# A change to a kernel

A Trainium2 kernel in Tile for eight cores. Each change is traced through the code before it is run; then its result is given, and at the end why.

## The inputs

From the reference program:

~~~python
kernel_name = 'mk_seq_postln_d1_jaxref_r8_bfee4a'
_drawn_inputs = setup_float32
def setup_float32(seed: int=0):
    np.random.seed(seed)
    _w = jnp.asarray
    def _L0_attn_setup():
        import jax, jax.numpy as jnp
        import numpy as np
        B, L, D, H = (2, 256, 128, 16)
        C = D // H
        SCALE = 1.0 / np.sqrt(D).astype(np.float32)
        key = jax.random.key(0)
        ks = jax.random.split(key, 5)
        return {'x': jax.random.normal(ks[0], (B, L, D), dtype=jnp.float32), 'w_qkv': jax.random.normal(ks[1], (3 * D, D), dtype=jnp.float32) * (1.0 / np.sqrt(D)), 'b_qkv': jax.random.normal(ks[2], (3 * D,), dtype=jnp.float32) * 0.02, 'w_o': jax.random.normal(ks[3], (D, D), dtype=jnp.float32) * (1.0 / np.sqrt(D)), 'b_o': jax.random.normal(ks[4], (D,), dtype=jnp.float32) * 0.02}
    _L0_attn_in = _L0_attn_setup()
    def _L0_ffn_setup():
        import jax, jax.numpy as jnp
        import numpy as np
        NUM_EXPERTS = 8
        N_EMBD = 128
        D_FF = 4 * N_EMBD
        B, S = (4, 256)
        key = jax.random.key(0)
        ks = jax.random.split(key, 6)
        x = jax.random.normal(ks[0], (B, S, N_EMBD), dtype=jnp.float32)
        gate_w = jax.random.normal(ks[1], (N_EMBD, NUM_EXPERTS), dtype=jnp.float32) * 0.02
        w1 = jax.random.normal(ks[2], (NUM_EXPERTS, N_EMBD, D_FF), dtype=jnp.float32) * 0.02
        b1 = jnp.zeros((NUM_EXPERTS, D_FF), dtype=jnp.float32)
        w2 = jax.random.normal(ks[3], (NUM_EXPERTS, D_FF, N_EMBD), dtype=jnp.float32) * 0.02
        b2 = jnp.zeros((NUM_EXPERTS, N_EMBD), dtype=jnp.float32)
        return {'x': x, 'gate_w': gate_w, 'w1': w1, 'b1': b1, 'w2': w2, 'b2': b2}
    _L0_ffn_in = _L0_ffn_setup()
    _d = {'L0_attn_x': _L0_attn_in['x'], 'L0_attn_w_qkv': _L0_attn_in['w_qkv'], 'L0_attn_b_qkv': _L0_attn_in['b_qkv'], 'L0_attn_w_o': _L0_attn_in['w_o'], 'L0_attn_b_o': _L0_attn_in['b_o'], 'L0_ffn_gate_w': _L0_ffn_in['gate_w'], 'L0_ffn_w1': _L0_ffn_in['w1'], 'L0_ffn_b1': _L0_ffn_in['b1'], 'L0_ffn_w2': _L0_ffn_in['w2'], 'L0_ffn_b2': _L0_ffn_in['b2']}
    _x0 = _d['L0_attn_x']
    _d['L0_attn_x'] = jax.random.normal(jax.random.fold_in(jax.random.key(0), 1), (8, 512, 128), dtype=_x0.dtype)
    del _x0
    return _d
def setup_float32(seed=0):
    import zlib
    import numpy as np
    out = dict(_drawn_inputs(seed))
    spreads = {'L0_ffn_b1': (0.0, 0.8), 'L0_ffn_b2': (0.0, 0.477)}
    factors = {'L0_attn_b_qkv': 4.89,
     'L0_attn_b_o': 5.421,
     'L0_ffn_gate_w': 3.068,
     'L0_ffn_w1': 6.179,
     'L0_ffn_w2': 5.617}
    for name, (base, spread) in spreads.items():
        noise = np.random.default_rng([zlib.crc32(name.encode()), seed]).standard_normal(out[name].shape)
        drawn = base * np.exp(spread * noise) if base else spread * noise
        out[name] = jnp.asarray(drawn.astype(out[name].dtype))
    for name, factor in factors.items():
        out[name] = (out[name] * factor).astype(out[name].dtype)
    return out
def setup_inputs():
    return {k: jnp.asarray(v).astype(jnp.bfloat16) for k, v in setup_float32(0).items()}
~~~

## The kernel

This version passes the check below. Parts that the changes do not touch are left out, as marked.

~~~python
import numpy as np
import concourse.bass as bass
import concourse.tile as tile
from concourse import mybir
from concourse.libnrt import get_dma_mask_from_physical, PhysicalAddress, ArmIdentity
BF = mybir.dt.bfloat16
F16 = mybir.dt.float16
F32 = mybir.dt.float32
I32 = mybir.dt.int32
U32 = mybir.dt.uint32
AF = mybir.ActivationFunctionType
OP = mybir.AluOpType
AX = mybir.AxisListType
ET = mybir.EngineType
SCALE = float(1.0 / np.sqrt(128.0))
EPS = 1e-5
CAP = 96
NS = 3
SAFE = 36.0
def input_shard_spec():
    return {"L0_attn_x": (("core_a", "core_b", "hbm"), None, None)}
def phys_of(arm, logical):
    for k in range(128):
        a = ArmIdentity(arm.node_id_4 * 128 + k, n=512 if arm.node_id_4 else 128)
        if a.logical == logical:
            return k
    raise AssertionError
def kernel(tc, ins, outs):
    nc = tc.nc
    out = outs[0]
    x = ins["L0_attn_x"]
    wqkv, bqkv = ins["L0_attn_w_qkv"], ins["L0_attn_b_qkv"]
    wo, bo = ins["L0_attn_w_o"], ins["L0_attn_b_o"]
    gw, w1, b1, w2, b2 = (ins["L0_ffn_" + k] for k in ("gate_w", "w1", "b1", "w2", "b2"))
    ar = np.arange(128)
    cf = np.zeros((128, 3 * 128 + 4 + 8 + 8), np.float32)
    cf[:, 0:128] = np.eye(128)
    cf[:, 128:256] = ar[:, None] < ar[None, :]
    cf[:, 256:384] = (ar[:, None] // 8) == (ar[None, :] // 8)
    for i in range(4):
        cf[:, 384 + i] = ((ar // 8) % 4 == i)
    for e in range(8):
        cf[:, 388 + e] = ar + CAP * e
        cf[0, 396 + e] = CAP * e
    cf_d = nc.inline_tensor(cf, name="constf")
    from contextlib import ExitStack
    with ExitStack() as st:
        P1 = st.enter_context(tc.tile_pool(name="p1", bufs=1))
# ... lines 49 to 56 stand in the diff
        x_sb = T([128, 4, 128], BF, "x_sb")
        nc.sync.dma_start(out=x_sb[:], in_=x[0].rearrange("(p t) d -> p t d", p=128))
        wq_sb = T([128, 3, 128], BF, "wq_sb")
        nc.scalar.dma_start(out=wq_sb[:], in_=wqkv[:, :].rearrange("(t p) d -> p t d", p=128))
        bq_sb = T([128, 3], BF, "bq_sb")
        nc.sync.dma_start(out=bq_sb[:], in_=bqkv[:].rearrange("(t p) -> p t", p=128))
        cst = T([128, 404], F32, "cst")
        nc.sync.dma_start(out=cst[:], in_=cf_d[:, :])
        wo_sb = T([128, 128], BF, "wo_sb")
        nc.sync.dma_start(out=wo_sb[:], in_=wo[:, :])
        gw_sb = T([128, 8], BF, "gw_sb")
        nc.sync.dma_start(out=gw_sb[:], in_=gw[:, :])
        w1_sb = T([128, 8, 512], BF, "w1_sb")
        nc.sync.dma_start(out=w1_sb[:], in_=w1[:, :, :].rearrange("e p f -> p e f"))
        bo_sb = T([128, 1], BF, "bo_sb")
        nc.sync.dma_start(out=bo_sb[:], in_=bo[:].rearrange("(e o) -> e o", o=1))
        b1r = T([128, 8, 512], BF, "b1r")
        w2_sb = T([128, 8, 4, 128], BF, "w2_sb")
# ... lines 75 to 118 stand in the diff
                nc.tensor.transpose(ps[:, n * 128:(n + 1) * 128], s, idb[:])
            copy(dst, ps[:, 0:128 * len(srcs)])
        xT = T([128, 512], BF, "xT")
        wT = T([128, 384], BF, "wT")
# ... lines 123 to 142 stand in the diff
                sl = slice(mc * 128, (mc + 1) * 128)
                nc.tensor.matmul(psv[:, sl], lhsT=xT[:, sl], rhs=wT[:, 256:384], start=True, stop=True)
            for i in range(4):
                src = psv[:].rearrange("p (m j c) -> p m j c", m=4, j=4)[:, :, :, 8 * i:8 * i + 8]
                dst = vz[:, i].rearrange("p m (j c) -> p m j c", j=4)[:, :, :, 8 * i:8 * i + 8]
                nc.vector.tensor_copy(dst, src)
                if i < 3:
                    nc.vector.tensor_scalar(kTm[:, i + 1, :], kT[:], cst[:, 385 + i:386 + i], None, op0=OP.mult)
        WG = T([128, 136], BF, "WG")
        WGl = T([128, 8], BF, "WGl")
        XG = T([128, 136], BF, "XG")
        brow = T([128, 136], BF, "brow")
        csn = T([128, 8], F32, "csn")
        trib = T([128, 128], BF, "trib")
# ... lines 157 to 179 stand in the diff
            nc.tensor.matmul(psg[:, 0:8], lhsT=wo_sb[:], rhs=gw_sb[:], start=True, stop=True)
            nc.tensor.matmul(psg[:, 8:16], lhsT=onesb[:], rhs=gw_sb[:], start=True, stop=True)
            nc.vector.tensor_copy(WG[:, 128:136], psg[:, 0:8])
            nc.vector.tensor_tensor(WGl[:], psg[:, 0:8], WG[:, 128:136], op=OP.subtract)
            nc.vector.tensor_scalar(csn[:], psg[:, 8:16], -1.0, None, op0=OP.mult)
        def derived_b():
            psb = psM.tile([1, 136], F32, name="ps_br", tag="m")
            kw = dict(skip_group_check=True)
            nc.tensor.matmul(psb[:, 0:128], lhsT=bo_sb[:], rhs=idb[:], start=True, stop=False, **kw)
            nc.tensor.matmul(psb[:, 128:136], lhsT=bo_sb[:], rhs=gw_sb[:], start=False, stop=False, **kw)
            nc.tensor.matmul(psb[:, 128:136], lhsT=bq_sb[:, 2:3], rhs=WGl[:], start=False, stop=False, **kw)
            nc.tensor.matmul(psb[:], lhsT=bq_sb[:, 2:3], rhs=WG[:], start=False, stop=True, **kw)
            nc.vector.tensor_copy(brow[0:1, :], psb[:])
            nc.vector.tensor_tensor(brow[32:33, :], psb[:], brow[0:1, :], op=OP.subtract)
        def guard(n):
            ps = psM.tile([128, 512], F32, name="ps_bd", tag="m")
            nc.tensor.matmul(ps[:], lhsT=blkb[:], rhs=sq[:, n, :], start=True, stop=True)
            nc.vector.tensor_reduce(mm[:, n:n + 1], ps[:], axis=AX.X, op=OP.max)
# ... lines 198 to 206 stand in the diff
            ps = psM.tile([128, 512], F32, name="ps_w1", tag="m")
            nc.tensor.matmul(ps[:], lhsT=nones[:], rhs=w1_sb[:, e, :], start=True, stop=False)
            nc.tensor.matmul(ps[:], lhsT=onr128[:], rhs=b1r[:, e, :], start=False, stop=True)
            return ps
# ... lines 211 to 220 stand in the diff
        def qk(u):
            c, i, jp = u // 8, (u // 2) % 4, u % 2
            S = psS.tile([128, 2, 512], F32, name="S")
            for mc in range(4):
                for hh in range(2):
                    r = slice(32 * (2 * jp + hh), 32 * (2 * jp + hh) + 32)
                    nc.tensor.matmul(S[:, hh, mc * 128:(mc + 1) * 128], lhsT=kTm[r, i, mc * 128:(mc + 1) * 128],
                                     rhs=qT[r, c * 128:(c + 1) * 128], start=True, stop=True,
                                     tile_position=(32 * (2 * jp + hh), 0))
            pt = PP.tile([128, 2, 512], BF, name="pt")
            nc.scalar.activation(pt[:], S[:], AF.Exp, scale=SCALE)
            return pt
        def av(nd, i, pts):
            kw = dict(skip_group_check=True)
            if i == 0:
                for j in range(4):
                    r = slice(32 * j, 32 * j + 32)
                    nc.tensor.matmul(nd[r, 0:256], lhsT=z32[:, 0:32], rhs=z32[:, 0:256], start=True, stop=False,
                                     tile_position=(0, 32 * j), **kw)
            for mc in range(4):
                for dn in range(2):
                    for j in range(4):
                        r = slice(32 * j, 32 * j + 32)
                        nc.tensor.matmul(nd[r, dn * 128:(dn + 1) * 128],
                                         lhsT=onz[:, i, :] if dn else vz[:, i, mc, r],
                                         rhs=pts[j // 2][:, j % 2, mc * 128:(mc + 1) * 128], start=False, stop=False,
                                         tile_position=(0, 32 * j), **kw)
            if i == 3:
                for j in range(4):
                    r = slice(32 * j, 32 * j + 32)
                    nc.tensor.matmul(nd[r, 0:256], lhsT=z32[:, 0:32], rhs=z32[:, 0:256], start=False, stop=True,
                                     tile_position=(0, 32 * j), **kw)
        def norm(t, nd, fast):
            rc = PW.tile([128, 128], F32, name="rc")
            if fast:
                lg = PW.tile([128, 128], F32, name="lg")
                nc.scalar.activation(lg[:], nd[:, 128:256], AF.Ln)
                nc.scalar.activation(rc[:], lg[:], AF.Exp, scale=-1.0)
            else:
                nc.vector.reciprocal(rc[:], nd[:, 128:256])
            nc.vector.tensor_tensor(headsT[:, t * 128:(t + 1) * 128], nd[:, 0:128], rc[:], op=OP.mult)
        def z_mm(t, xt=None, ht=None):
            sl = slice(t * 128, (t + 1) * 128)
            xt = xT[:, sl] if xt is None else xt
            ht = headsT[:, sl] if ht is None else ht
            pz = psM.tile([128, 136], F32, name="ps_z", tag="m")
            kw = dict(skip_group_check=True)
            nc.tensor.matmul(pz[:], lhsT=xt, rhs=XG[:], start=True, stop=False, **kw)
            nc.tensor.matmul(pz[:], lhsT=onr[:], rhs=brow[:], start=False, stop=False, **kw)
            nc.tensor.matmul(pz[:, 128:136], lhsT=ht, rhs=WGl[:], start=False, stop=False, **kw)
            nc.tensor.matmul(pz[:], lhsT=ht, rhs=WG[:], start=False, stop=True, **kw)
            return pz
        def ln_stats(src):
            bs = PW.tile([128, 6], F32, name="bs")
            nc.vector.bn_stats(bs[:], src)
            mv = PW.tile([128, 2], F32, name="mv")
            nc.vector.bn_aggr(mv[:], bs[:])
            ve = PW.tile([128, 1], F32, name="ve")
            nc.vector.tensor_scalar(ve[:], mv[:, 1:2], EPS, None, op0=OP.add)
            rs = PW.tile([128, 1], F32, name="rs")
            nc.gpsimd.tensor_tensor(rs[:], ve[:], mhalf[:], op=OP.pow)
            return mv, rs
        def onehot(t, pz, mv):
            L = PW.tile([128, 8], F32, name="L")
            nc.vector.scalar_tensor_tensor(L[:], csn[:], mv[:, 0:1], pz[:, 128:136], op0=OP.mult, op1=OP.add)
            mx = PW.tile([128, 8], F32, name="mx")
            nc.vector.max(mx[:], L[:])
            ix = PW.tile([128, 8], U32, name="ix")
# ... lines 289 to 291 left out
            nc.vector.tensor_scalar(oh[:, t, :], iota8[:], ixf[:], None, op0=OP.is_equal)
            return L, mx
        def x1_out(t, pz, mv, rs, which):
            dst = x1b if which == 0 else x1
            nc.vector.tensor_scalar(dst[:, t, :], pz[:, 0:128], mv[:, 0:1], rs[:], op0=OP.subtract, op1=OP.mult)
        def prob_pow(L, mx, rs):
            Ls = PW.tile([128, 8], F32, name="Ls")
            nc.vector.tensor_scalar(Ls[:], L[:], mx[:, 0:1], rs[:], op0=OP.subtract, op1=OP.mult)
            ex = PW.tile([128, 8], F32, name="ex")
            nc.gpsimd.tensor_tensor(ex[:], ebase[:], Ls[:], op=OP.pow)
            return ex
        def prob_sum(t, ex):
            sm = PW.tile([128, 1], F32, name="sm")
            nc.vector.reduce_sum(sm[:], ex[:], axis=AX.X)
            nc.vector.reciprocal(pw_[:, t:t + 1], sm[:])
        def post_dve(t, pz):
            mv, rs = ln_stats(pz[:, 0:128])
            L, mx = onehot(t, pz, mv)
            x1_out(t, pz, mv, rs, 0)
            x1_out(t, pz, mv, rs, 1)
            return prob_pow(L, mx, rs)
        def rank_mm(t):
            pk = psM.tile([128, 8], F32, name="ps_k", tag="m")
            nc.tensor.matmul(pk[:], lhsT=onr[:], rhs=baser[:], start=True, stop=False)
            for tt in range(t):
                nc.tensor.matmul(pk[:], lhsT=onesb[:], rhs=oh[:, tt, :], start=False, stop=False)
            nc.tensor.matmul(pk[:], lhsT=trib[:], rhs=oh[:, t, :], start=False, stop=True)
            return pk
        def rank_dve(t, pk):
            jk = PW.tile([128, 8], F32, name="jk")
            pos = PW.tile([128, 1], F32, name="pos")
            nc.vector.scalar_tensor_tensor(jk[:], pk[:], 1.0, oh[:, t, :], op0=OP.mult, op1=OP.mult, accum_out=pos[:])
            nc.vector.tensor_scalar(perm[:, t, :], iosl[:], pos[:], None, op0=OP.is_equal)
            dp = PW.tile([128, 128], F16, name="dp")
            nc.vector.tensor_scalar(dp[:], id16[:], pos[:], None, op0=OP.mult)
            return dp
        def pos_bc(t, dp):
            pp = psM.tile([128, 128], F32, name="ps_p", tag="m")
# ... lines 330 to 337 stand in the diff
        def gather_mm(h):
            ps = psM.tile([128, H], F32, name="ps_g", tag="m")
            for t in range(NS):
                nc.tensor.matmul(ps[:], lhsT=x1b[:, t, :], rhs=perm[:, t, h * H:(h + 1) * H],
                                 start=(t == 0), stop=(t == NS - 1))
            return ps
        def gather_ev(h, ps):
            nc.vector.tensor_scalar(xs[:, h * H:(h + 1) * H], ps[:], 1.0, None, op0=OP.add)
        def overflow():
# ... lines 347 to 357 stand in the diff
            for k in range(2):
                e = 2 * e2 + k
                for c in range(4):
                    nc.tensor.matmul(S[:, k, c * CAP:(c + 1) * CAP], lhsT=w1p[:, e, c * 128:(c + 1) * 128],
                                     rhs=xs[:, e * CAP:(e + 1) * CAP], start=True, stop=True)
            nc.scalar.activation(hs[:, 2 * e2:2 * e2 + 2].rearrange("p a b c -> p a (b c)"), S[:, :, 0:4 * CAP], AF.Gelu)
        ysb = T([128, 8, 128], BF, "ysb")
        def ffn2_sparse_mm(ps, h, ks):
            for k in ks:
                e = 4 * h + k
                for c in range(4):
                    nc.tensor.matmul(ps[0:CAP, k, :], lhsT=hs[:, e, c, :], rhs=w2_sb[:, e, c, :],
                                     start=(c == 0), stop=(c == 3))
        def ffn2_sparse_ev(ps, h):
            nc.vector.tensor_tensor(ysb[0:CAP, 4 * h:4 * h + 4, :], ps[0:CAP], b2bc[0:CAP, 4 * h:4 * h + 4, :], op=OP.add)
        def combine_mm(t):
            ps = psN.tile([128, 128], F32, name="ps_cb", tag="nd")
            for e in range(8):
                nc.tensor.matmul(ps[:], lhsT=permT[0:CAP, e, t * 128:(t + 1) * 128], rhs=ysb[0:CAP, e, :],
                                 start=(e == 0), stop=(e == 7))
            return ps
        def combine_acc(t, ps):
            a = PW.tile([128, 128], F32, name="acc_s")
            nc.vector.scalar_tensor_tensor(a[:], ps[:], pw_[:, t:t + 1], x1[:, t, :], op0=OP.mult, op1=OP.add)
            return a
        def final_out(dst, a, mv, rs):
            nc.vector.tensor_scalar(dst, a[:], mv[:, 0:1], rs[:], op0=OP.subtract, op1=OP.mult)
        x1T = T([128, 128], BF, "x1T")
        def x1_transpose(t):
            ps = psM.tile([128, 128], BF, name="ps_xt", tag="m")
            nc.tensor.transpose(ps[:], x1b[:, t, :], idb[:])
            nc.vector.tensor_scalar(x1T[:], ps[:], 1.0, None, op0=OP.add)
        def ffn1_dense(e2):
            S = psS.tile([128, 2, 512], F32, name="S")
            for k in range(2):
                e = e2 * 2 + k
                for c in range(4):
                    nc.tensor.matmul(S[:, k, c * 128:(c + 1) * 128], lhsT=w1p[:, e, c * 128:(c + 1) * 128],
                                     rhs=x1T[:], start=True, stop=True)
            h = PP.tile([128, 2, 512], BF, name="pt")
            nc.scalar.activation(h[:], S[:], AF.Gelu)
            return h
        def dense_init(t):
            G = PW.tile([128, 8], F32, name="G")
            nc.vector.tensor_scalar(G[:], oh[:, t, :], pw_[:, t:t + 1], None, op0=OP.mult)
            psg = psM.tile([8, 128], F32, name="ps_gt", tag="m")
            nc.tensor.transpose(psg[:], G[:], cst[:, 0:128])
            GT = PW.tile([8, 128], BF, name="GT")
            nc.vector.tensor_copy(GT[:], psg[:])
            psb = psM.tile([128, 128], F32, name="ps_b", tag="m")
            nc.tensor.matmul(psb[:], lhsT=GT[:], rhs=b2_sb[:], start=True, stop=True)
# ... lines 409 to 431 stand in the diff
                    d0 = 32 * j + 8 * i
                    S = psS.tile([128, 2, 512], F32, name="S")
                    nc.tensor.matmul(S[:, 0, :], lhsT=qf[r, :], rhs=kTm[r, i, :], start=True, stop=True,
                                     tile_position=(32 * j, 0))
                    m = PW.tile([128, 1], F32, name="em")
                    nc.vector.reduce_max(m[:], S[:, 0, :], axis=AX.X)
                    nm = PW.tile([128, 1], F32, name="enm")
                    nc.vector.tensor_scalar(nm[:], m[:], -SCALE, None, op0=OP.mult)
                    pe = PP.tile([128, 2, 512], BF, name="pt")
                    dn = PW.tile([128, 1], F32, name="edn")
                    nc.scalar.activation(pe[:, 0, :], S[:, 0, :], AF.Exp, bias=nm[:], scale=SCALE, accum_out=dn[:])
                    rd = PW.tile([128, 1], F32, name="erd")
                    nc.vector.reciprocal(rd[:], dn[:])
                    nc.vector.tensor_scalar(pe[:, 0, :], pe[:, 0, :], rd[:], None, op0=OP.mult)
                    pst = psM.tile([128, 512], BF, name="ps_et", tag="m")
                    for mc in range(4):
                        nc.tensor.transpose(pst[:, mc * 128:(mc + 1) * 128], pe[:, 0, mc * 128:(mc + 1) * 128], idb[:])
                    nc.vector.tensor_copy(pe[:, 1, :], pst[:])
                    for mc in range(4):
                        nc.tensor.matmul(ph[:, d0:d0 + 8], lhsT=pe[:, 1, mc * 128:(mc + 1) * 128],
                                         rhs=vz[:, i, mc, d0:d0 + 8], start=(mc == 0), stop=(mc == 3))
            hb = PW.tile([128, 128], BF, name="hb")
# ... lines 454 to 500 stand in the diff
                    dp[c] = rank_dve(c, pk)
                if c >= 0 and i == 2:
                    pos_bc(c, dp[c])
# ... lines 504 to 573 stand in the diff
~~~

## The check

Each version is built for the chip and then run in the instruction-level simulator with its race detector on. The run must end, and the outputs must be finite and agree with the reference within bounds. A version can fail by a data race, a semaphore race, a deadlock, NaN or inf, wrong values, a read of memory that it has not written, or a refusal by the build. The simulator fills memory that was never written with NaN and refuses most reads of bytes that still belong to an earlier tile. Tile gives a tile its slot at its first write; tiles of one tag take their slots in the order in which the code first writes them, while other ready work may be reordered; a deadlock over slots is found when the kernel is built.

## Change 1, to the kernel above

~~~diff
--- before.py
+++ after.py
@@ -49,8 +49,8 @@
         PW = st.enter_context(tc.tile_pool(name="pw", bufs=3))
         PP = st.enter_context(tc.tile_pool(name="pp", bufs=6))
         psS = st.enter_context(tc.tile_pool(name="psS", bufs=2, space=bass.MemoryType.PSUM))
-        psN = st.enter_context(tc.tile_pool(name="psN", bufs=2, space=bass.MemoryType.PSUM))
-        psM = st.enter_context(tc.tile_pool(name="psM", bufs=2, space=bass.MemoryType.PSUM))
+        psN = st.enter_context(tc.tile_pool(name="psN", bufs=1, space=bass.MemoryType.PSUM))
+        psM = st.enter_context(tc.tile_pool(name="psM", bufs=3, space=bass.MemoryType.PSUM))
         nc.scalar.preload_act_table_set("natural_log_exp_and_others")
         def T(shape, dt, name):
             return P1.tile(shape, dt, name=name)
@@ -75,44 +75,22 @@
         b2_sb = T([8, 128], BF, "b2_sb")
         b2bc = T([128, 8, 128], BF, "b2bc")
         iof = T([128, 128], F32, "iof")
-        nc.gpsimd.iota(iof[:], pattern=[[1, 128]], base=0, channel_multiplier=-1, allow_small_or_imprecise_dtypes=True)
         idb = T([128, 128], BF, "idb")
         z32 = T([128, 512], BF, "z32")
-        nc.vector.memset(z32[:], 0.0)
-        nc.vector.tensor_scalar(idb[:], iof[:], 0.0, None, op0=OP.is_equal)
         onz = T([128, 4, 32], BF, "onz")
-        nc.vector.memset(onz[:], 0.0)
-        for i in range(4):
-            nc.vector.memset(onz[:, i, 8 * i:8 * i + 8], 1.0)
         vz = T([128, 4, 4, 128], BF, "vz")
-        nc.gpsimd.memset(vz[:].rearrange("p a b c -> p (a b c)").bitcast(U32), 0)
-        nc.gpsimd.memset(b1r[:].rearrange("p a b -> p (a b)").bitcast(U32), 0)
-        nc.sync.dma_start(out=b1r[0:1], in_=b1[:, :].rearrange("(o e) f -> o e f", o=1))
-        nc.sync.dma_start(out=w2_sb[:], in_=w2[:, :, :].rearrange("e (c p) d -> p e c d", p=128))
-        nc.sync.dma_start(out=b2_sb[:], in_=b2[:, :])
-        nc.sync.dma_start(out=b2bc[:], in_=b2[:, :].rearrange("(o e) d -> o e d", o=1).broadcast_to([128, 8, 128]))
         nones = T([128, 128], BF, "nones")
-        nc.vector.memset(nones[:], -1.0 / 128)
         onr128 = T([128, 128], BF, "onr128")
-        nc.vector.memset(onr128[:], 0.0)
-        nc.vector.memset(onr128[0:1, :], 1.0 / 128)
         mhalf = T([128, 1], F32, "mhalf")
-        nc.vector.memset(mhalf[:], -0.5)
         ebase = T([128, 8], F32, "ebase")
-        nc.vector.memset(ebase[:], float(np.e))
         onesb = T([128, 128], BF, "onesb")
-        nc.vector.memset(onesb[:], 1.0)
         ones16 = T([128, 128], F16, "ones16")
-        nc.vector.memset(ones16[:], 1.0)
         onr = T([128, 128], BF, "onr")
-        nc.vector.memset(onr[:], 0.0)
-        nc.vector.memset(onr[0:1, :], 1.0)
-        nc.vector.memset(onr[32:33, :], 1.0)
         iota8 = T([128, 8], F32, "iota8")
-        nc.gpsimd.iota(iota8[:], pattern=[[1, 8]], base=0, channel_multiplier=0, allow_small_or_imprecise_dtypes=True)
         iosl = T([128, 8 * CAP], F16, "iosl")
-        nc.gpsimd.iota(iosl[:], pattern=[[1, 8 * CAP]], base=0, channel_multiplier=0, allow_small_or_imprecise_dtypes=True)
-        land = T([128, 8, 4, 128], BF, "land")
+        landA = T([128, 8, NS, 128], BF, "landA")
+        landB = T([128, 8, 128], BF, "landB")
+        bqf = T([128, 3], F32, "bqf")
         def transp(dst, srcs, copy):
             ps = psM.tile([128, 512], BF, name="ps_t", tag="m")
             for n, s in enumerate(srcs):
@@ -123,20 +101,46 @@
         qT = T([128, 512], BF, "qT")
         kT = T([128, 512], BF, "kT")
         kTm = T([128, 4, 512], BF, "kTm")
-        bqf = T([128, 3], F32, "bqf")
         def proj(k):
             ps = psM.tile([128, 512], F32, name="ps_q", tag="m")
             nc.tensor.matmul(ps[:], lhsT=wT[:, k * 128:(k + 1) * 128], rhs=xT[:], start=True, stop=True)
             return ps
-        with tc.manual_schedule(engines={ET.Activation, ET.PE, ET.DVE}):
-            nc.vector.tensor_copy(bqf[:], bq_sb[:])
+        with tc.manual_schedule(engines={ET.Activation, ET.PE, ET.DVE, ET.Pool}):
+            nc.gpsimd.iota(iof[:], pattern=[[1, 128]], base=0, channel_multiplier=-1, allow_small_or_imprecise_dtypes=True)
+            nc.vector.memset(z32[:], 0.0)
+            nc.vector.tensor_scalar(idb[:], iof[:], 0.0, None, op0=OP.is_equal)
+            warm = psS.tile([128, 2, 512], F32, name="S")
+            for k in range(8):
+                nc.tensor.matmul(warm[:, k % 2, :], lhsT=z32[:, 0:128], rhs=z32[:], start=True, stop=True)
+            nc.gpsimd.memset(vz[:].rearrange("p a b c -> p (a b c)").bitcast(U32), 0)
+            nc.gpsimd.tensor_copy(bqf[:], bq_sb[:])
+            nc.vector.memset(onz[:], 0.0)
+            for i in range(4):
+                nc.vector.memset(onz[:, i, 8 * i:8 * i + 8], 1.0)
+            nc.vector.memset(nones[:], -1.0 / 128)
+            nc.vector.memset(onr128[:], 0.0)
+            nc.vector.memset(onr128[0:1, :], 1.0 / 128)
+            nc.vector.memset(mhalf[:], -0.5)
+            nc.vector.memset(ebase[:], float(np.e))
+            nc.vector.memset(onesb[:], 1.0)
+            nc.vector.memset(ones16[:], 1.0)
+            nc.vector.memset(onr[:], 0.0)
+            nc.vector.memset(onr[0:1, :], 1.0)
+            nc.vector.memset(onr[32:33, :], 1.0)
             transp(xT[:], [x_sb[:, t, :] for t in range(4)], nc.vector.tensor_copy)
-            transp(wT[:], [wq_sb[:, t, :] for t in range(3)], nc.scalar.copy)
+            transp(wT[:, 128:256], [wq_sb[:, 1, :]], nc.scalar.copy)
+            transp(wT[:, 0:128], [wq_sb[:, 0, :]], nc.scalar.copy)
             psk = proj(1)
             psq = proj(0)
+            nc.vector.tensor_scalar(kTm[:, 0, :], psk[:], bqf[:, 1:2], cst[:, 384:385], op0=OP.add, op1=OP.mult)
             nc.scalar.activation(qT[:], psq[:], AF.Identity, bias=bqf[:, 0:1])
             nc.scalar.activation(kT[:], psk[:], AF.Identity, bias=bqf[:, 1:2])
-            nc.vector.tensor_scalar(kTm[:, 0, :], psk[:], bqf[:, 1:2], cst[:, 384:385], op0=OP.add, op1=OP.mult)
+            transp(wT[:, 256:384], [wq_sb[:, 2, :]], nc.vector.tensor_copy)
+            nc.gpsimd.memset(b1r[:].rearrange("p a b -> p (a b)").bitcast(U32), 0)
+        nc.sync.dma_start(out=w2_sb[:], in_=w2[:, :, :].rearrange("e (c p) d -> p e c d", p=128))
+        nc.sync.dma_start(out=b2_sb[:], in_=b2[:, :])
+        nc.sync.dma_start(out=b2bc[:], in_=b2[:, :].rearrange("(o e) d -> o e d", o=1).broadcast_to([128, 8, 128]))
+        nc.sync.dma_start(out=b1r[0:1], in_=b1[:, :].rearrange("(o e) f -> o e f", o=1))
         def v_proj():
             psv = psM.tile([128, 512], F32, name="ps_v", tag="m")
             for mc in range(4):
@@ -157,23 +161,28 @@
         blkb = T([128, 128], BF, "blkb")
         id16 = T([128, 128], F16, "id16")
         baser = T([128, 8], BF, "baser")
-        flag = T([1, 1], I32, "flag")
-        fb = T([1, 1], F32, "fb")
+        flag = T([128, 1], I32, "flag")
+        fmask = T([128, 64], U32, "fmask")
+        yoX = T([128, 4, 128], BF, "yoX")
+        fb = T([128, 1], F32, "fb")
         w1p = T([128, 8, 512], BF, "w1p")
         sq = T([128, 2, 512], BF, "sq")
         mm = T([128, 2], F32, "mm")
-        bd = T([128, 1], BF, "bd")
+        bd = T([128, 1], F32, "bd")
         def pool_consts():
+            nc.gpsimd.tensor_copy(blkb[:], cst[:, 256:384])
+            nc.gpsimd.tensor_tensor(sq[:, 0, :], qT[:], qT[:], op=OP.mult)
+            nc.gpsimd.tensor_tensor(sq[:, 1, :], kT[:], kT[:], op=OP.mult)
+            nc.gpsimd.memset(brow[:], 0.0)
             nc.gpsimd.tensor_scalar(XG[:, 0:128], cst[:, 0:128], 2.0, None, op0=OP.mult)
             nc.gpsimd.tensor_scalar(XG[:, 128:136], gw_sb[:], 2.0, None, op0=OP.mult)
-            nc.gpsimd.memset(brow[:], 0.0)
+            nc.gpsimd.iota(iota8[:], pattern=[[1, 8]], base=0, channel_multiplier=0, allow_small_or_imprecise_dtypes=True)
+            nc.gpsimd.iota(iosl[:], pattern=[[1, 8 * CAP]], base=0, channel_multiplier=0, allow_small_or_imprecise_dtypes=True)
             nc.gpsimd.tensor_copy(trib[:], cst[:, 128:256])
             nc.gpsimd.tensor_copy(baser[:], cst[:, 396:404])
             nc.gpsimd.tensor_copy(id16[:], cst[:, 0:128])
-            nc.gpsimd.tensor_copy(blkb[:], cst[:, 256:384])
-            nc.gpsimd.tensor_tensor(sq[:, 0, :], qT[:], qT[:], op=OP.mult)
-            nc.gpsimd.tensor_tensor(sq[:, 1, :], kT[:], kT[:], op=OP.mult)
-            nc.gpsimd.memset(land[:].rearrange("p a b c -> p (a b c)").bitcast(U32), 0)
+            nc.gpsimd.memset(landA[:].rearrange("p a b c -> p (a b c)").bitcast(U32), 0)
+            nc.gpsimd.memset(landB[:].rearrange("p a b -> p (a b)").bitcast(U32), 0)
         def derived_a():
             transp(WG[:, 0:128], [wo_sb[:]], nc.vector.tensor_copy)
             psg = psM.tile([128, 16], F32, name="ps_wg", tag="m")
@@ -198,9 +207,11 @@
             if n == 1:
                 nc.vector.tensor_tensor(bd[:], mm[:, 0:1], mm[:, 1:2], op=OP.mult)
         def guard_flag():
-            ps2 = psM.tile([1, 128], F32, name="ps_bd2", tag="m")
-            nc.tensor.matmul(ps2[:], lhsT=bd[:], rhs=idb[:], start=True, stop=True)
-            bm = T([1, 1], F32, "bm")
+            db = T([128, 128], BF, "db")
+            nc.vector.tensor_scalar(db[:], idb[:], bd[:], None, op0=OP.mult)
+            ps2 = psM.tile([128, 128], F32, name="ps_bd2", tag="m")
+            nc.tensor.matmul(ps2[:], lhsT=onesb[:], rhs=db[:], start=True, stop=True)
+            bm = T([128, 1], F32, "bm")
             nc.vector.tensor_reduce(bm[:], ps2[:], axis=AX.X, op=OP.max)
             nc.vector.tensor_scalar(fb[:], bm[:], (SAFE / SCALE) ** 2, None, op0=OP.is_gt)
         def fold_mm(e):
@@ -211,10 +222,10 @@
         def fold_add(e, ps):
             nc.vector.tensor_tensor(w1p[:, e, :], ps[:], w1_sb[:, e, :], op=OP.add)
         headsT = T([128, 512], BF, "headsT")
-        x1 = T([128, 4, 128], F32, "x1")
-        x1b = T([128, 4, 128], BF, "x1b")
-        pw_ = T([128, 4], F32, "pw_")
-        oh = T([128, 4, 8], BF, "oh")
+        x1 = T([128, 5, 128], F32, "x1")
+        x1b = T([128, 5, 128], BF, "x1b")
+        pw_ = T([128, 5], F32, "pw_")
+        oh = T([128, 5, 8], BF, "oh")
         yo = T([128, 4, 128], BF, "yo")
         perm = T([128, NS, 8 * CAP], BF, "perm")
         posT = T([128, NS * 128], F16, "posT")
@@ -330,8 +341,9 @@
             nc.tensor.matmul(pp[:], lhsT=ones16[:], rhs=dp[:], start=True, stop=True)
             sl = slice(t * 128, (t + 1) * 128)
             nc.vector.tensor_copy(posT[:, sl], pp[:])
-            for e in range(8):
-                nc.gpsimd.tensor_scalar(permT[0:CAP, e, sl], posT[0:CAP, sl], cst[0:CAP, 388 + e:389 + e], None, op0=OP.is_equal)
+        def build_permT(es):
+            for e in es:
+                nc.vector.tensor_scalar(permT[0:CAP, e, :], posT[0:CAP, :], cst[0:CAP, 388 + e:389 + e], None, op0=OP.is_equal)
         xs = T([128, 8 * CAP], BF, "xs")
         permT = T([128, 8, NS * 128], BF, "permT")
         H = 4 * CAP
@@ -347,11 +359,12 @@
             ps = psM.tile([128, 8], F32, name="ps_c", tag="m")
             for t in range(NS):
                 nc.tensor.matmul(ps[:], lhsT=onesb[:], rhs=oh[:, t, :], start=(t == 0), stop=(t == NS - 1))
-            cm = T([1, 1], F32, "cm")
-            nc.vector.tensor_reduce(cm[:], ps[0:1, :], axis=AX.X, op=OP.max)
-            f2 = T([1, 1], F32, "f2")
-            nc.vector.tensor_scalar(f2[:], cm[:], float(CAP), fb[:], op0=OP.is_gt, op1=OP.max)
-            nc.vector.tensor_copy(flag[:], f2[:])
+            cm = T([128, 1], F32, "cm")
+            nc.vector.tensor_reduce(cm[:], ps[:], axis=AX.X, op=OP.max)
+            nc.vector.tensor_scalar(flag[:], cm[:], float(CAP), fb[:], op0=OP.is_gt, op1=OP.max)
+            nc.vector.tensor_copy(fmask[:], flag[:].broadcast_to([128, 64]))
+        def pick(t):
+            nc.vector.copy_predicated(yo[:, t, :].bitcast(U32), fmask[:], yoX[:, t, :].bitcast(U32))
         hs = T([128, 8, 4, CAP], BF, "hs")
         def ffn1_sparse(e2):
             S = psS.tile([128, 2, 512], F32, name="S")
@@ -409,23 +422,25 @@
             acc = PW.tile([128, 128], F32, name="acc")
             nc.vector.tensor_tensor(acc[:], psb[:], x1[:, t, :], op=OP.add)
             return G, acc
-        def ffn2_dense_mm(e, h):
-            psy = psM.tile([128, 128], F32, name="ps_y", tag="m")
-            for c in range(4):
-                nc.tensor.matmul(psy[:], lhsT=h[:, e % 2, c * 128:(c + 1) * 128], rhs=w2_sb[:, e, c, :],
-                                 start=(c == 0), stop=(c == 3))
+        def ffn2_dense_mm(e2, h):
+            psy = psM.tile([128, 2, 128], F32, name="ps_y", tag="m")
+            for k in range(2):
+                for c in range(4):
+                    nc.tensor.matmul(psy[:, k, :], lhsT=h[:, k, c * 128:(c + 1) * 128], rhs=w2_sb[:, 2 * e2 + k, c, :],
+                                     start=(c == 0), stop=(c == 3))
             return psy
-        def ffn2_dense_acc(e, psy, G, acc):
-            nc.vector.scalar_tensor_tensor(acc[:], psy[:], G[:, e:e + 1], acc[:], op0=OP.mult, op1=OP.add)
+        def ffn2_dense_acc(e2, psy, G, acc):
+            for k in range(2):
+                e = 2 * e2 + k
+                nc.vector.scalar_tensor_tensor(acc[:], psy[:, k, :], G[:, e:e + 1], acc[:], op0=OP.mult, op1=OP.add)
         def ffn2_dense(e2, h, G, acc):
-            for e in (2 * e2, 2 * e2 + 1):
-                ffn2_dense_acc(e, ffn2_dense_mm(e, h), G, acc)
+            ffn2_dense_acc(e2, ffn2_dense_mm(e2, h), G, acc)
         def exact_tile(t):
             qf = T([128, 128], BF, "qf")
             nc.vector.tensor_copy(qf[:], qT[:, bass.ds(t * 128, 128)])
             xf = T([128, 128], BF, "xf")
             nc.vector.tensor_copy(xf[:], xT[:, bass.ds(t * 128, 128)])
-            ph = psN.tile([128, 128], F32, name="ps_h", tag="nd")
+            ph = psM.tile([128, 128], F32, name="ps_h", tag="m")
             for j in range(4):
                 for i in range(4):
                     r = slice(32 * j, 32 * j + 32)
@@ -454,47 +469,68 @@
             nc.vector.tensor_copy(hb[:], ph[:])
             hf = T([128, 128], BF, "hf")
             transp(hf[:], [hb[:]], nc.vector.tensor_copy)
-            prob_sum(3, post_dve(3, z_mm(3, xf[:], hf[:])))
-            x1_transpose(3)
-            G, acc = dense_init(3)
+            prob_sum(4, post_dve(4, z_mm(4, xf[:], hf[:])))
+            x1_transpose(4)
+            G, acc = dense_init(4)
             for e2 in range(4):
                 ffn2_dense(e2, ffn1_dense(e2), G, acc)
             yt = T([128, 128], BF, "yt")
             final_out(yt[:], acc, *ln_stats(acc[:]))
-            nc.vector.tensor_copy(yo[:, bass.ds(t, 1), :].rearrange("p o d -> p (o d)"), yt[:])
+            nc.vector.tensor_copy(yoX[:, bass.ds(t, 1), :].rearrange("p o d -> p (o d)"), yt[:])
         def exact_all():
             with tc.For_i(0, 4, 1) as t:
                 exact_tile(t)
-        with tc.manual_schedule(engines={ET.Activation, ET.PE, ET.DVE}):
+        cc_cm = tc.collective(replica_groups=[list(range(8))], shared_outs=[landA[:], landB[:]], sems=2)
+        def send(cc, land, src, sem, first):
+            for arm in tc.SwitchCoreId([ET.Pool], n=128):
+                rank = arm.logical % 8
+                base = arm.logical - rank
+                root = phys_of(arm, base)
+                if rank != 0:
+                    pa = PhysicalAddress.from_phys(root)
+                    cc.remote_dma(land[:, rank], src, remote_sem=sem, pid=pa.pnc, routing_id=pa.rid,
+                                  dma_engine_mask=get_dma_mask_from_physical(int(arm) % 128, root))
+                else:
+                    if first:
+                        cc.wait_entry_barrier(synchronizes=[landA[:], landB[:]])
+                    inc = 0
+                    for r in range(1, 8):
+                        inc += bin(get_dma_mask_from_physical(phys_of(arm, base + r), int(arm) % 128)).count("1")
+                    cc.wait_inc(sem, inc, acquire=[land[:]])
+        with tc.manual_schedule(engines={ET.Activation, ET.PE, ET.DVE, ET.Pool}):
             pts = {0: qk(0), 1: qk(1)}
+            pool_consts()
+            cc = cc_cm.__enter__()
             v_proj()
-            pool_consts()
             nds, ex, dp = {}, {}, {}
-            def attn_slot(P):
-                c, i = P // 4, P % 4
+            def attn_qk(P):
                 for u in (2 * P + 2, 2 * P + 3):
                     if u < 32:
                         pts[u] = qk(u)
+            def attn_av(P):
+                c, i = P // 4, P % 4
                 if i == 0:
                     nds[c] = psN.tile([128, 512], F32, name="nd", tag="nd")
                 av(nds[c], i, (pts.pop(2 * P), pts.pop(2 * P + 1)))
+            folds = {2: 0, 3: 1, 5: 2, 6: 3, 7: 4, 9: 5, 10: 6, 11: 7}
+            for P in range(15):
+                attn_qk(P)
+                attn_av(P)
+                c, i = P // 4 - 1, P % 4
                 if i == 3:
-                    norm(c, nds[c], c == 3)
-            folds = {1: 0, 2: 1, 3: 2, 5: 3, 6: 4, 7: 5, 10: 6, 11: 7}
-            for P in range(15):
-                attn_slot(P)
-                c, i = P // 4 - 1, P % 4
-                fp = None
+                    norm(P // 4, nds[P // 4], False)
                 if P == 0:
                     derived_a()
                 if P == 1:
                     derived_b()
-                if P in (8, 9):
-                    guard(P - 8)
-                if P == 12:
+                    guard(0)
+                if P == 2:
+                    guard(1)
+                if P == 3:
                     guard_flag()
                 if c >= 0 and i == 0:
                     ex[c] = post_dve(c, z_mm(c))
+                fp = None
                 if c >= 0 and i == 1:
                     pk = rank_mm(c)
                     fp = fold_mm(folds[P]) if P in folds else None
@@ -504,70 +540,65 @@
                     prob_sum(c, ex[c])
                 if P in folds:
                     fold_add(folds[P], fp or fold_mm(folds[P]))
-            g0 = gather_mm(0)
-            gather_ev(0, g0)
-            overflow()
-            attn_slot(15)
-            g1 = gather_mm(1)
+                if P == 14:
+                    overflow()
+                    gather_ev(0, gather_mm(0))
+            attn_av(15)
+            rv = nc.values_load(flag[0:1, 0:1], min_val=0, max_val=1, skip_runtime_bounds_check_because="0 or 1 by is_gt")
+            with tc.If(rv > 0):
+                exact_all()
+            norm(3, nds[3], True)
             pz = z_mm(3)
-            gather_ev(1, g1)
+            build_permT(range(0, 2))
             ffn1_sparse(0)
             ffn1_sparse(1)
             mv, rs = ln_stats(pz[:, 0:128])
             L, mx = onehot(3, pz, mv)
+            g1 = gather_mm(1)
             x1_out(3, pz, mv, rs, 0)
             x1_transpose(3)
+            gather_ev(1, g1)
             x1_out(3, pz, mv, rs, 1)
             ex3 = prob_pow(L, mx, rs)
             ffn1_sparse(2)
             ffn1_sparse(3)
-            ys = [psN.tile([128, 4, 128], F32, name="ps_ys", tag="nd") for _ in range(1)]
-            ffn2_sparse_mm(ys[0], 0, (0, 1))
+            build_permT(range(2, 8))
+            ys0 = psM.tile([128, 4, 128], F32, name="ps_ys", tag="m")
+            ffn2_sparse_mm(ys0, 0, (0, 1))
             hd = [ffn1_dense(0)]
             prob_sum(3, ex3)
+            hd.append(ffn1_dense(1))
+            ffn2_sparse_mm(ys0, 0, (2, 3))
+            ffn2_sparse_ev(ys0, 0)
             G3, acc3 = dense_init(3)
-            hd.append(ffn1_dense(1))
-            ffn2_sparse_mm(ys[0], 0, (2, 3))
-            ffn2_sparse_ev(ys[0], 0)
             hd.append(ffn1_dense(2))
+            ys1 = psM.tile([128, 4, 128], F32, name="ps_ys", tag="m")
+            ffn2_sparse_mm(ys1, 1, (0, 1))
+            hd.append(ffn1_dense(3))
+            ffn2_sparse_mm(ys1, 1, (2, 3))
+            ffn2_sparse_ev(ys1, 1)
             ffn2_dense(0, hd[0], G3, acc3)
-            hd.append(ffn1_dense(3))
-            ys.append(psN.tile([128, 4, 128], F32, name="ps_ys", tag="nd"))
-            ffn2_sparse_mm(ys[1], 1, (0, 1, 2, 3))
-            ffn2_sparse_ev(ys[1], 1)
+            a0 = combine_acc(0, combine_mm(0))
+            f0 = ln_stats(a0[:])
             ffn2_dense(1, hd[1], G3, acc3)
-            cb = combine_mm(0)
-            a0 = combine_acc(0, cb)
-            ffn2_dense(2, hd[2], G3, acc3)
-            f0 = ln_stats(a0[:])
             a1 = combine_acc(1, combine_mm(1))
             f1 = ln_stats(a1[:])
             final_out(yo[:, 0, :], a0, *f0)
+            ffn2_dense(2, hd[2], G3, acc3)
             a2 = combine_acc(2, combine_mm(2))
             f2 = ln_stats(a2[:])
             final_out(yo[:, 1, :], a1, *f1)
             ffn2_dense(3, hd[3], G3, acc3)
             f3 = ln_stats(acc3[:])
             final_out(yo[:, 2, :], a2, *f2)
+            for t in range(NS):
+                pick(t)
+            send(cc, landA, yo[:, 0:NS, :], cc.sems[0], True)
             final_out(yo[:, 3, :], acc3, *f3)
-        rv = nc.values_load(flag[0:1, 0:1], min_val=0, max_val=1)
-        with tc.If(rv > 0):
-            exact_all()
-        with tc.collective(replica_groups=[list(range(8))], shared_outs=[land[:]], sems=1) as cc:
-            (recv,) = cc.sems
-            for arm in tc.SwitchCoreId([ET.Pool], n=128):
-                rank = arm.logical % 8
-                base = arm.logical - rank
-                root = phys_of(arm, base)
-                if rank != 0:
-                    pa = PhysicalAddress.from_phys(root)
-                    cc.remote_dma(land[:, rank], yo[:], remote_sem=recv, pid=pa.pnc, routing_id=pa.rid,
-                                  dma_engine_mask=get_dma_mask_from_physical(int(arm) % 128, root))
-                else:
-                    cc.wait_entry_barrier(synchronizes=[land[:]])
-                    inc = 0
-                    for r in range(1, 8):
-                        inc += bin(get_dma_mask_from_physical(phys_of(arm, base + r), int(arm) % 128)).count("1")
-                    cc.wait_inc(recv, inc, acquire=[land[:]])
-        nc.sync.dma_start(out=out[0].rearrange("(p t) d -> p t d", p=128), in_=yo[:])
-        nc.sync.dma_start(out=out[1:8].rearrange("r (p t) d -> p r t d", p=128), in_=land[:, 1:8])
+            pick(3)
+            send(cc, landB, yo[:, 3, :], cc.sems[1], False)
+            cc_cm.__exit__(None, None, None)
+        ov = out[:, :, :].rearrange("r (p t) d -> p r t d", p=128)
+        nc.sync.dma_start(out=ov[:, 0], in_=yo[:])
+        nc.sync.dma_start(out=ov[:, 1:8, 0:NS], in_=landA[:, 1:8])
+        nc.scalar.dma_start(out=ov[:, 1:8, NS], in_=landB[:, 1:8])
~~~

### Trace

1. Hunks in order.
 - Pools: psN 2→1 slots, psM 2→3.
 - Setup: the memsets and iotas move into a manual schedule that now includes Pool; `land` splits into landA [128,8,3,128] and landB [128,8,128].
 - Prologue: `warm` matmuls on tag S; `wT` transposed in three parts; the b1r, w2, b2 and b2bc DMAs come later.
 - Scratch: flag, fb and cm become 128 partitions high; fmask, yoX and db are new; bd becomes F32; x1, x1b, pw_ and oh get a fifth tile.
 - pool_consts reordered; guard_flag uses ones × diag; permT is built on VectorE by `build_permT`.
 - `pick` is a predicated copy from yoX to yo.
 - Dense FFN2 puts two experts in one PSUM tile; `ps_h` moves to psM tag "m".
 - exact_tile uses index 4 and writes yoX.
 - The collective is entered early, with two semaphores and two sends.
 - Main loop: qk/av split, folds and guards moved, the If moved ahead of `norm(3…)`, tail reordered, three output DMAs.

2. PSUM space. S is 2×512×4 = 4096 B, two banks; two slots make 4. psN makes 1 and psM 3, so 8 of 8. Could `warm` open a new tag? Its name is "S", and `h = PP.tile(..., name="pt")` shares the tag of `pt` by name, while T passes only names; hence it shares S's two slots. SBUF grows by roughly 1 KiB for yoX plus under 2 KiB of small tiles; landA + landB = 6144 + 2048 = 8192 B, equal to the old land.

3. psN with one slot. nds[0] is written at P=0..3; `norm(P // 4, ...)` at P=3 reads it before the P=4 `z32` matmul opens nds[1]. The same holds at P=7/8 and 11/12. nds[3] lasts from P=12 through attn_av(15), then `norm(3, nds[3], True)`. Does anything take psN between? `ps_h` now uses psM and ps_ys is psM, so no. Then combine_mm(0), combine_acc(0), combine_mm(1): each reader is emitted before the next writer.

4. psM with three slots, prologue: xT, wk, wq, psk, psq, wv. psk takes the slot of xT, whose copy is emitted earlier; wv takes wq's. Middle, P=5: pk and fold's ps_w1 are both live, two of three. Tail: pz is live, then g1, then ps_xt: three. gather 0's tile was read by `gather_ev(0, ...)` before pz. ys0 comes after `gather_ev(1, g1)` and `x1_out(3, pz, mv, rs, 1)`, so slots exist. ps_gt and ps_b come after `ffn2_sparse_ev(ys0, 0)`; ys1 is evacuated before the first psy.

5. ps_h in psM: across 16 heads ph stays live while pst is transient, two live tiles, and three slots come from a free pool. `hb` is copied before transp and z_mm. Even z_mm(4), then ps_xt after x1_out, fits.

6. Prologue data. idb needs iof from Pool, emitted first. proj(1) needs wT 128:256 and proj(0) needs 0:128; both are written before. wT 256:384 is written before v_proj. bqf is copied by Pool before its users. vz's Pool memset precedes the copies in v_proj. b1r's memset is emitted before its row-0 DMA, and fold_mm(0) at P=2 comes after both in program order, so Tile has writers to wait on.

7. pool_consts. sq and blkb are first, for guard(0) at P=1 and guard(1) at P=2; brow's memset is before derived_b; XG, iota8, trib and baser are before P=4 and P=5. All are on Pool ahead of the first `pow`. The landA/landB memsets precede `cc_cm.__enter__()`.

8. Guard. db[p,q] = bd[p] on the diagonal; `onesb` as lhsT sums partitions, so every row holds bd[q] and the max is the old value on all partitions. bd is an F32 pointer, fb F32. In overflow, ps from `onesb` is equal on all 128 rows; `flag` is 0/1 in I32 and fmask is its broadcast. overflow runs at P=14 after oh[2] (P=12). Partition 0 still feeds values_load.

9. Folds: keys 2,3,5,6,7,9,10,11 give 0..7 once each. fp is set to None before the i==1 branch. perm for t=2 is written at P=13, posT's last part at P=14; build_permT and gather come later. permT[0:96,e,:] and posT[0:96,:] are both [96,384], with a [96,1] F32 scalar, legal on VectorE. All eight experts are built before combine_mm(0).

10. Dense FFN2: psy[:, k] are two complete groups in a bank. k=1's start clears bits after k=0 finished, and nothing adds to k=0 later; data is kept. By the Trainium skill's PSUM page, start clears bits, not data. G columns 2e2+k match the w2 index.

11. PW has three slots: mv/rs of f0 and f1 are live together, then f1,f2, then f2,f3. acc_s totals three. PP: four hd tiles of six.

12. If placement. Everything exact_tile reads (qT, kTm, vz, WG, XG, w1p, w2_sb and others) is written earlier; of the shared tiles it writes x1T, yoX and slot 4 of x1, x1b, oh and pw_. Does it clobber x1T for tile 3? `x1_transpose(3)` comes later. The activation tables change in the branch; the Trainium skill says the back end places a load before activations that need one.

13. yoX when the If is not taken: `nc.vector.copy_predicated(yo..., fmask[:], yoX[:, t, :].bitcast(U32))` reads bytes that nothing ran to write. Do NaNs reach yo? fmask is 0 everywhere, so no element is replaced. Both views are U32, [128,64] against fmask [128,64], so the fill is an integer pattern, not a float. yoX has its own single-slot space in p1, not an earlier tile's. The stale read is therefore harmless in value; whether an unselected read is itself refused is the remaining question, and never-written memory is described as NaN-filled rather than refused.

14. Sends. landA[:, rank] is [128,3,128], as yo[:,0:3,:]; landB[:, rank] is [128,128], as yo[:,3,:]. Each send has its own semaphore, and root waits for the sum of mask bits of seven senders on each, so no other increment can meet either wait. The first wait_entry_barrier names both lands. Could Pool's wait on root starve f3? `f3 = ln_stats(acc3[:])`, the last Pool `pow`, is emitted before the first send; final_out(3) is VectorE only. Senders never wait on root's data, so no cycle. final_out(3) writes yo[:,3], disjoint from the first send's source.

15. Output: ov[:,1:8,0:3] matches landA[:,1:8] and ov[:,1:8,3] matches landB; `acquire=[land[:]]` orders them on root. Together with ov[:,0] every row is written once.

16. Weighing: slots, values and semaphores close. The riskiest access is pick's read of unwritten yoX, closed by the zero fmask and the U32 view; next is the If and the core switch inside a manual schedule, whose builder rules are not printed. A pass is forecast.

Verdict before the run: it passes the check (chance of passing: 75 in 100).

### Result

The version read memory that it had not written, or went out of bounds.

~~~text
concourse.bass_interp.WorkerFailure: Worker process crashed during simulation: 1 (exit code 1), 2 (exit code 1), 3 (exit code 1), 4 (exit code 1), 5 (exit code 1), 6 (exit code 1), 7 (exit code 1), 8 (exit code 1)
Worker 1 raised RuntimeError: Attempt to read data for sbuf tensor yoX_225 (id: 51) accessed memory that's uninitialized
(The other workers' errors are in this exception's `raised`, and on stderr.)
~~~

## Trying a fix

Step 13 found the place: the message's yoX_225 is yoX, written only under `tc.If(rv > 0)` and read by every `pick(t)`. It left open whether an unselected read is refused; it is. yoX needs an unconditional write before the If; `pool_consts` already zeroes landA and landB.

~~~diff
--- before.py
+++ after.py
@@ -184,4 +184,5 @@
             nc.gpsimd.memset(landA[:].rearrange("p a b c -> p (a b c)").bitcast(U32), 0)
             nc.gpsimd.memset(landB[:].rearrange("p a b -> p (a b)").bitcast(U32), 0)
+            nc.gpsimd.memset(yoX[:].rearrange("p a b -> p (a b)").bitcast(U32), 0)
         def derived_a():
             transp(WG[:, 0:128], [wo_sb[:]], nc.vector.tensor_copy)
~~~

The memset covers all 512 elements of every partition of yoX and stands before the If, so all four picks read written bytes while the exact branch can still overwrite them. It adds one Pool write and no space, slot or semaphore. The main risk is a fault hidden behind the crash: the sends and the output DMAs come after the first pick and may not have run yet. Chance of passing: 83 in 100.

The patched version passed the check.

The run confirms that the unconditional memset satisfies the check, and that the sends and output DMAs behind the first pick pass too; the patched version was not run on a chip. It only quiets the check: with `fmask` at 0 the zeros reach no output, and the branch overwrites all four tiles. It gives up no part of the change, only adds one Pool write ahead of later Pool work. The setup memsets on VectorE are another place.

## Why change 1 failed

A predicated copy reads its whole source in this check, whatever the mask holds; the run shows this, and the check's list fails a version for reading memory that it has not written. Before the change the exact branch wrote straight into `yo`, which `final_out` had already filled, so a skipped branch left nothing unwritten. On a chip the unselected bytes would be stale data that the mask is meant to drop, so only the checker likely objects.

The trace in hindsight. Step 13's "The stale read is therefore harmless in value" is not contradicted by the runs. Its false clause is "never-written memory is described as NaN-filled rather than refused": the check's own list names "a read of memory that it has not written" as a failure, with no exception for values that go unused. Step 16 then called this access "closed by the zero fmask and the U32 view", which closes the value, not the read.

Step 14 is also off where it lets the count hold Pool on root: `cc.wait_inc(sem, inc, acquire=[land[:]])` without `block_collective=True` itself holds no engine; later accesses of that land buffer wait. Its conclusion of no cycle agrees with the pass of the patched version.

To carry over. When a change replaces a branch's direct write by an unconditional masked copy, check that the copy's source has a writer on the path where the branch is skipped; a mask of zeros does not make the source unread for this checker.
